# Four modulated layers of selective scans and attention over a batch

A Trainium2 kernel in raw Bass, and a series of changes to it. Each change is traced through the code, then its result is given.

The kernel runs four layers on 16 batch items, with three state-space scans of 32 units each as its backbone. For every unit, ACT writes decay factors into `ps_da`, PE broadcasts B into `ps_b` (two units at a time), DVE multiplies it into `dbu` and runs `tensor_tensor_scan`, GpSimd multiplies by C, and PE sums the states in `ps_y`. Counting semaphores (`b_full`, `dbu_done`, `da_ready`, `scan_done`, `g_ready`, `g_used`, `y_taken`) order these steps. The rest of the layers is cut into pieces, and `Between` releases those pieces between units when a common `tick` passes their positions. A barrier that clears the semaphores ends each `run`.

## The inputs

The reference program's inputs, by name, type and shape:

~~~text
x: float32 [16, 256, 256]
cond_2048: float32 [16, 512]
cond_1024: float32 [16, 256]
itok_S_0_1023: int32 [256]
mask_BxS_ff1: float32 [16, 256]
mask_BxSx1_fk1: float32 [16, 256, 1]
L0_cond_norm1_g: float32 [256]
L0_cond_norm1_b: float32 [256]
L0_cond_norm2_g: float32 [256]
L0_cond_norm2_b: float32 [256]
L0_cond_Wx: float32 [512, 256]
L0_cond_bx: float32 [512]
L0_cond_Wz: float32 [512, 256]
L0_cond_bz: float32 [512]
L0_cond_Wf: float32 [256, 512]
L0_cond_bf: float32 [256]
L0_cond_Wada: float32 [768, 512]
L0_cond_bada: float32 [768]
L0_cond_Wc1: float32 [512, 512]
L0_cond_bc1: float32 [512]
L0_cond_Wc2: float32 [512, 512]
L0_cond_bc2: float32 [512]
L0_cond_Wdbc1: float32 [96, 512]
L0_cond_Wdt1: float32 [512, 64]
L0_cond_bdt1: float32 [512]
L0_cond_Alog1: float32 [512, 16]
L0_cond_Dp1: float32 [512]
L0_cond_Wdbc2: float32 [96, 512]
L0_cond_Wdt2: float32 [512, 64]
L0_cond_bdt2: float32 [512]
L0_cond_Alog2: float32 [512, 16]
L0_cond_Dp2: float32 [512]
L1_cond_W_ada: float32 [512, 768]
L1_cond_b_ada: float32 [768]
L1_cond_gamma: float32 [256]
L1_cond_beta: float32 [256]
L1_cond_W_in: float32 [256, 1024]
L1_cond_conv_w: float32 [512, 1, 4]
L1_cond_conv_b: float32 [512]
L1_cond_W_xp: float32 [512, 96]
L1_cond_W_dt: float32 [64, 512]
L1_cond_b_dt: float32 [512]
L1_cond_A_log: float32 [512, 16]
L1_cond_D_param: float32 [512]
L1_cond_W_out: float32 [512, 256]
L2_cond_norm_w: float32 [256]
L2_cond_norm_b: float32 [256]
L2_cond_q_w: float32 [256, 256]
L2_cond_q_b: float32 [256]
L2_cond_k_w: float32 [256, 256]
L2_cond_k_b: float32 [256]
L2_cond_v_w: float32 [256, 256]
L2_cond_v_b: float32 [256]
L2_cond_emb_w: float32 [512, 512]
L2_cond_emb_b: float32 [512]
L2_cond_sb_norm_w: float32 [256]
L2_cond_sb_norm_b: float32 [256]
L2_cond_out_w: float32 [256, 256]
L2_cond_out_b: float32 [256]
L3_cond_ln_w: float32 [256]
L3_cond_ln_b: float32 [256]
L3_cond_Wq: float32 [256, 256]
L3_cond_bq: float32 [256]
L3_cond_Wk: float32 [256, 256]
L3_cond_bk: float32 [256]
L3_cond_Wv: float32 [256, 256]
L3_cond_bv: float32 [256]
L3_cond_W_emb: float32 [512, 512]
L3_cond_b_emb: float32 [512]
L3_cond_ln2_w: float32 [256]
L3_cond_ln2_b: float32 [256]
L3_cond_W_out: float32 [256, 256]
L3_cond_b_out: float32 [256]
~~~

## The kernel

This version passes the check below. Parts that the changes do not touch are left out, as marked.

~~~python
from contextlib import ExitStack
import numpy as np
import concourse.bass as bass
from concourse import mybir
F32 = mybir.dt.float32
I32 = mybir.dt.int32
ALU = mybir.AluOpType
ACT = mybir.ActivationFunctionType
AX = mybir.AxisListType
P = 128
B, T, D = 16, 256, 256
E, N, R = 512, 16, 64
TB, DB, EB = T // P, D // P, E // P
CT = 4
C2 = 2 * D
CB_ = C2 // P
H2, DH2 = 16, D // 16
HPB = 4
H3, DH3 = 8, D // 8
EPS = 1e-5
NEG = 1e6
HALF = EB // 2
UNITS = (EB // HALF) * N
LAG = 4
RESET = 1e37
ADAW = [3 * D, 3 * D, 2 * D, 2 * D]
NADA = sum(ADAW)
WEIGHTS = dict(wx=(DB, E), wf=(EB, D), wdlt0=(EB, R), wbc0=(EB, 2 * N), wdlt1=(EB, R), wbc1=(EB, 2 * N),
# ... lines 29 to 31 left out
COLUMNS = dict(n2g=DB, n2b=DB, bx=EB, bz=EB, bc0=EB, bc1=EB, bdt0=EB, bdt1=EB, bdt2=EB,
# ... lines 33 to 35 left out
BIASROWS = ["bf", "bv2", "bo2", "bq3", "bv3", "bo3"]
NORMROWS = 8
CHUNK = 4
CHUNKS = N // CHUNK
NDBU, NHST, NG, NSC = 2, 3, 2, 3
def offsets(widths):
    at, out = 0, {}
    for name, w in widths.items():
        out[name] = (at, w)
        at += w
    return out, at
WOFF, WTOT = offsets({k: a * b for k, (a, b) in WEIGHTS.items()})
COFF, CTOT = offsets(COLUMNS)
SEMS = """
# ... lines 50 to 65 left out
def build(nc, dram, out):
    with ExitStack() as ctx:
        def sb(name, shape, dt=F32):
            return ctx.enter_context(nc.sbuf_tensor(name, shape, dt))
        def ps(name, shape):
            return ctx.enter_context(nc.psum_tensor(name, shape, F32))
        S = {n: ctx.enter_context(nc.semaphore(n)) for n in SEMS}
# ... lines 73 to 75 left out
        mod_rows = nc.dram_tensor("mod_rows", (B, 4 * D), F32, kind="Internal").ap()
        c_rows = nc.dram_tensor("c_rows", (3, N, T), F32, kind="Internal").ap()
        W = sb("weights", [P, WTOT])
        w = {k: W[:, WOFF[k][0]:WOFF[k][0] + a * b].rearrange("p (k m) -> p k m", k=a)
             for k, (a, b) in WEIGHTS.items()}
        CO = sb("columns", [P, CTOT])
# ... lines 82 to 100 left out
        def bank(k, m=None):
            return ps_w[:, k, :] if m is None else ps_w[:, k, :].rearrange("p (a n) -> p a n", a=m)
        pair = ps_v[:, :].rearrange("p (a n) -> p a n", a=2)
        with ExitStack() as pro:
            def sbp(name, shape, dt=F32):
                return pro.enter_context(nc.sbuf_tensor(name, shape, dt))
# ... lines 107 to 119 left out
            with nc.Block() as block:
# ... lines 121 to 127 left out
                ALL_LOADED = 16 * len(loads)
                @block.sync
                def _(sp):
                    for dst, src in loads:
                        sp.dma_start(dst, src).then_inc(S["loaded"], 16)
                    sp.wait_ge(S["rows_ready"], 1)
                    sp.dma_start(mod_rows, rows[:, 0:4, :].rearrange("b r d -> b (r d)")).then_inc(S["rows_stored"], 16)
                    sp.wait_ge(S["rows_stored"], 16)
# ... lines 136 to 138 left out
                    def done(ins):
                        nonlocal n
                        n += 1
                        ins.then_inc(S["pool_chain"], 1)
                        pool.wait_ge(S["pool_chain"], n)
# ... lines 144 to 207 left out
                def _(dve):
                    n = 0
                    def done(ins):
                        nonlocal n
                        n += 1
                        ins.then_inc(S["dve_chain"], 1)
                        dve.wait_ge(S["dve_chain"], n)
# ... lines 215 to 226 left out
                    for layer, (lo, dst) in enumerate(zip(where, (0, 4, 6, 8))):
                        sc = lo + (D if layer < 2 else 0)
                        sh = lo + (0 if layer < 2 else D)
                        gain, shift = norm_rows[:, 2 * layer, :], norm_rows[:, 2 * layer + 1, :]
                        nc.vector.scalar_tensor_tensor(out=rows[:, dst, :], in0=mods[:, sc:sc + D], scalar=1.0,
# ... lines 232 to 241 left out
                    nc.vector.tensor_tensor(z1b[:, :], ps_y[:, 0, 0:EB], c["bc0"], ALU.add)
                    nc.vector.tensor_tensor(z2b[:, :], ps_y[:, 0, EB:2 * EB], c["bc1"], ALU.add).then_inc(S["foldb_done"], 1)
                    dve.wait_ge(S["cols_full"], 1)
                    nc.vector.tensor_copy(mod_cols[:, :, :].rearrange("p q b -> p (q b)"),
                                          ps_b[:, 0:6 * DB * B]).then_inc(S["cols_taken"], 1)
                    dve.wait_ge(S["alog_exp"], 3)
                    a = acoef[:, :, :, :].rearrange("p s e n -> p (s e n)")
                    nc.vector.tensor_scalar(a, a, -1.0, None, ALU.mult).then_inc(S["alog_done"], 1)
                    dve.wait_ge(S["gather_ready"], TB)
                    dve.wait_ge(S["foldb_done"], 1)
                    dve.wait_ge(S["cols_taken"], 1)
                    dve.wait_ge(S["alog_done"], 1)
                    dve.wait_ge(S["fold_taken"], 4)
            nc.multi_engine_barrier(list(mybir.ALL_ENGINES), sems_to_clear=all_sems)
        u_s = [sb(f"u{s}", [P, EB, T]) for s in range(3)]
        delta = [sb(f"delta{s}", [P, EB, T]) for s in range(3)]
        du = [sb(f"du{s}", [P, EB, T]) for s in range(3)]
        bcm = [sb(f"bcm{s}", [P, TB, 2 * N]) for s in range(3)]
        dlt = sb("dlt", [R, T])
        ct = sb("ct", [N, T])
        c_bc = sb("c_bc", [P, N, T])
        dbu = sb("dbu", [P, NDBU, 2, HALF, T])
        hst = sb("hst", [P, NHST, HALF, T])
        g = sb("g", [P, NG, HALF, T])
        yt = [u[:, :, :].rearrange("p e t -> p (e t)").rearrange("p (h t c) -> p h t c", h=2, t=TB) for u in u_s]
        x0 = sb("x0", [P, TB, D])
        x1 = sb("x1", [P, TB, D])
        xr = sb("xr", [P, TB, D])
        x2 = sb("x2", [P, TB, D])
        xa = sb("xa", [P, TB, D])
        xn = sb("xn", [P, TB, D])
        xT = sb("xT", [P, DB, T])
        rows_bc = sb("rows_bc", [P, 3, D])
        gate1 = sb("gate1", [P, D])
        act_x = sb("act_x", [P, EB, T])
        act_z = sb("act_z", [P, EB, T])
        yg = sb("yg", [P, EB, T])
        xm = sb("xm", [P, EB, CT - 1 + T])
        acc = yg
        soft = xm[:, :, 0:T]
        tmp = sb("tmp", [P, TB, D])
        cols1 = sb("cols1", [P, 2 * DB])
        cols23 = sb("cols23", [P, 4 * DB])
        masks = sb("masks", [P, 2 * TB])
        st = sb("stats", [P, 4, TB, 6])
        mv = sb("mv", [P, 4, TB, 2])
        nrm = sb("nrm", [P, 4, 6, TB])
        xn_x = sb("xn_x", [P, TB, D])
        xT_x = sb("xT_x", [P, DB, T])
        qT = sb("qT", [P, EB, T])
        kT = sb("kT", [P, EB, T])
        v2 = sb("v2", [P, TB, H2, DH2 + 1])
        pr = sb("pr", [P, NSC, TB, T])
        mx = sb("mx", [P, 2, 2, TB])
        pT = sb("pT", [P, 2, TB, T])
        rec = sb("rec", [P, 2, TB, H2 // 2])
        yv = sb("yv", [P, TB, D])
        maskrow = sb("maskrow", [P, T])
        keymask = sb("keymask", [P, T])
        r3 = sb("r3", [P, 4, 16])
        bd = sb("bd", [P, DB, P])
        kmax = sb("kmax", [P, 4, DB])
        class Chain:
            def __init__(self, eng, sem):
                self.eng, self.sem, self.n = eng, sem, 0
            def mark(self, ins):
                self.n += 1
                ins.then_inc(self.sem, 1)
                return self.n
            def done(self, ins):
                self.eng.wait_ge(self.sem, self.mark(ins))
        class Scans:
            def __init__(self, order):
                self.order = order
                self.units = UNITS * len(order)
            def at(self, u):
                return self.order[u // UNITS][0], u % UNITS // N, u % N
            def begins(self, eng, u):
                if u % UNITS == 0 and self.order[u // UNITS][1]:
                    eng.wait_ge(S["prep_done"], self.order[u // UNITS][1])
            def tensor(self, pe, tick):
                self.broadcast_b(pe, 0)
                for u in range(self.units + LAG):
                    if u % 2 == 0 and u + 2 < self.units:
                        self.broadcast_b(pe, u + 2)
                    if u >= LAG:
                        self.sum_states(pe, u - LAG)
                    tick(u)
            def broadcast_b(self, pe, u):
                self.begins(pe, u)
                s, _, n = self.at(u)
                if u >= 2:
                    pe.wait_ge(S["dbu_done"], u // 2)
                for j in range(2):
                    for t in range(TB):
                        last = nc.tensor.matmul(ps_b[:, j * T + t * P:j * T + (t + 1) * P],
                                                bcm[s][:, t, n + j:n + j + 1].broadcast_to([P, P]), ident[:, :],
                                                is_transpose=True, start=True, stop=True)
                last.then_inc(S["b_full"], 1)
            def sum_states(self, pe, u):
                s, hh, n = self.at(u)
                if n == 0:
                    if u >= N:
                        pe.wait_ge(S["y_taken"], u // N)
                    for t in range(TB):
                        for e in range(HALF):
                            last = nc.tensor.matmul(ps_y[:, t, e * P:(e + 1) * P],
                                                    u_s[s][:, hh * HALF + e, t * P:(t + 1) * P], ident[:, :],
                                                    is_transpose=True, start=(t == 0 and e == 0), stop=False,
                                                    skip_group_check=True)
                pe.wait_ge(S["g_ready"], u + 1)
                for t in range(TB):
                    for e in range(HALF):
                        last = nc.tensor.matmul(ps_y[:, t, e * P:(e + 1) * P],
                                                g[:, u % NG, e, t * P:(t + 1) * P], ident[:, :],
                                                is_transpose=True, start=False, stop=(n == N - 1),
                                                skip_group_check=True)
                last.then_inc(S["g_used"], 1)
            def scalar(self, act, tick):
                for u in range(self.units + LAG):
                    if u < self.units:
                        self.begins(act, u)
                        s, hh, n = self.at(u)
                        if u >= 2:
                            act.wait_ge(S["scan_done"], u - 1)
                        for e in range(HALF):
                            eb = hh * HALF + e
                            last = nc.scalar.activation(ps_da[:, u % 2, e, :], delta[s][:, eb, :], ACT.Exp,
                                                        scale=acoef[:, s, eb, n:n + 1])
                        last.then_inc(S["da_ready"], 1)
                    v = u - LAG
                    if v >= 0 and v % N == N - 1:
                        s, hh, _ = self.at(v)
                        act.wait_ge(S["g_used"], v + 1)
                        nc.scalar.activation(yt[s][:, hh, :, :], ps_y[:, :, :], ACT.Copy).then_inc(S["y_taken"], 1)
                    tick(u)
            def with_b(self, dve, u):
                s, hh, _ = self.at(u)
                dve.wait_ge(S["b_full"], u // 2 + 1)
                if u >= 2 * NDBU:
                    dve.wait_ge(S["scan_done"], u - 2 * NDBU + 2)
                nc.vector.tensor_tensor(dbu[:, u // 2 % NDBU, :, :, :],
                                        du[s][:, hh * HALF:(hh + 1) * HALF, :].unsqueeze(1).broadcast_to([P, 2, HALF, T]),
                                        ps_b[:, :].rearrange("p (j t) -> p j t", j=2).unsqueeze(2)
                                        .broadcast_to([P, 2, HALF, T]), ALU.mult).then_inc(S["dbu_done"], 1)
            def vector(self, dve, tick):
                self.with_b(dve, 0)
                for u in range(self.units):
                    if u % 2 == 0:
                        if u + 2 < self.units:
                            self.with_b(dve, u + 2)
                        dve.wait_ge(S["dbu_done"], u // 2 + 1)
                    s, _, _ = self.at(u)
                    dve.wait_ge(S["da_ready"], u + 1)
                    if u >= NHST:
                        dve.wait_ge(S["g_ready"], u - NHST + 1)
                    def line(a):
                        a = a.rearrange("p e t -> p (e t)")
                        return a[:, HALF * T - 1::-1] if s == 1 else a
                    nc.vector.tensor_tensor_scan(line(hst[:, u % NHST, :, :]), line(ps_da[:, u % 2, :, :]),
                                                 line(dbu[:, u // 2 % NDBU, u % 2, :, :]), 0.0, ALU.mult,
                                                 ALU.add).then_inc(S["scan_done"], 1)
                    tick(u)
                for u in range(self.units, self.units + LAG):
                    tick(u)
            def gpsimd(self, pool):
                for u in range(self.units):
                    n = u % N
                    if u % UNITS < N and n % CHUNK == 0:
                        pool.wait_ge(S[f"c_in_{n // CHUNK}"], 16 * (u // UNITS + 1))
                    pool.wait_ge(S["scan_done"], u + 1)
                    if u >= NG:
                        pool.wait_ge(S["g_used"], u - NG + 1)
                    nc.gpsimd.tensor_tensor(g[:, u % NG, :, :], hst[:, u % NHST, :, :],
                                            c_bc[:, n, :].unsqueeze(1).broadcast_to([P, HALF, T]),
                                            ALU.mult).then_inc(S["g_ready"], 1)
                pool.wait_ge(S["y_taken"], 2 * len(self.order))
                pool.wait_ge(S["g_used"], self.units)
            def sync(self, sp, tick):
                for j in range(CHUNKS):
                    self.load_c(sp, 0, j)
                for u in range(self.units + LAG):
                    k, v = divmod(u - N - CHUNK, UNITS)
                    if v % CHUNK == 0 and v // CHUNK < CHUNKS and 0 <= k < len(self.order) - 1:
                        if v == 0 and self.order[k + 1][1]:
                            sp.wait_ge(S["c_stored"], 16 * self.order[k + 1][1])
                        sp.wait_ge(S["g_ready"], k * UNITS + N + v + CHUNK)
                        self.load_c(sp, k + 1, v // CHUNK)
                    tick(u)
            def load_c(self, sp, k, j):
                sp.dma_start(c_bc[:, j * CHUNK:(j + 1) * CHUNK, :].rearrange("p n t -> p (n t)"),
                             c_rows[self.order[k][0], j * CHUNK:(j + 1) * CHUNK, :].rearrange("n t -> (n t)")
                             .partition_broadcast(P)).then_inc(S[f"c_in_{j}"], 16)
                self.loads[j] = k + 1
            loads = [0] * CHUNKS
            def wait_c(self, sp):
                for j in range(CHUNKS):
                    if self.loads[j]:
                        sp.wait_ge(S[f"c_in_{j}"], 16 * self.loads[j])
        def norm(ch, slot, src, scale_shift):
            ve = nc.vector
            for t in range(TB):
                last = ch.mark(ve.bn_stats(st[:, slot, t, :], src[:, t, :]))
            ch.eng.wait_ge(ch.sem, last)
            for t in range(TB):
                last = ch.mark(ve.bn_aggr(mv[:, slot, t, :], st[:, slot, t, :]))
            ch.eng.wait_ge(ch.sem, last)
            k = nrm[:, slot, :, :]
            ch.done(ve.tensor_scalar(k[:, 0, :], mv[:, slot, :, 1], EPS, None, ALU.add))
            ch.mark(ve.tensor_scalar(k[:, 1, :], k[:, 0, :], -0.5, None, ALU.mult))
            ch.done(ve.tensor_scalar(k[:, 2, :].bitcast(I32), k[:, 0, :].bitcast(I32), -0.5, 1597463007.0,
                                     ALU.mult, ALU.add))
            a, b = 2, 3
            for _ in range(3):
                ch.done(ve.tensor_tensor(k[:, 4, :], k[:, a, :], k[:, a, :], ALU.mult))
                ch.done(ve.tensor_tensor(k[:, 5, :], k[:, 4, :], k[:, 1, :], ALU.mult))
                ch.done(ve.scalar_tensor_tensor(out=k[:, b, :], in0=k[:, 5, :], scalar=1.5, in1=k[:, a, :],
                                                op0=ALU.add, op1=ALU.mult))
                a, b = b, a
            for t in range(TB):
                last = scale_shift(t, mv[:, slot, t, 0:1], k[:, a, t:t + 1])
            return last
        def plain(src, dst):
            def go(t, mean, inv):
                return nc.vector.tensor_scalar(dst[:, t, :], src[:, t, :], mean, inv, ALU.subtract, ALU.mult)
            return go
        def turn(src, dst, full):
            for d in range(DB):
                for t in range(TB):
                    last = nc.tensor.matmul(dst[:, d, t * P:(t + 1) * P], src[:, t, d * P:(d + 1) * P],
                                            ident[:, :], is_transpose=True, start=True, stop=True)
            last.then_inc(full, 1)
        def project(dst, weight, m0, m, rhs, kb):
            for k in range(kb):
                last = nc.tensor.matmul(dst, weight[:, k, m0:m0 + m], rhs[:, k, :], start=(k == 0), stop=(k == kb - 1))
            return last
        def to_tokens(dst, lhs, t, weight, kb, bias=None):
            for k in range(kb):
                last = nc.tensor.matmul(dst, lhs[:, k, t * P:(t + 1) * P], weight[:, k, :], start=(k == 0),
                                        stop=(bias is None and k == kb - 1))
            if bias is not None:
                last = nc.tensor.matmul(dst, ones[R:R + 1, :], brow[0:1, BIASROWS.index(bias), :], start=False, stop=True)
            return last
# ... lines 485 to 524 left out
        def prep_vector(dve, ch, s, r, edge, t0):
            bdt = (c["bdt0"], c["bdt1"], c["bdt2"])[s]
            for k in range(2):
                dve.wait_ge(S["dt_full"], 2 * r + k + 1)
                for j in range(2):
                    eb = 2 * k + j
                    last = nc.vector.tensor_scalar(soft[:, eb, :], pair[:, j, :], bdt[:, eb:eb + 1], 30.0,
                                                   ALU.add, ALU.min)
                last.then_inc(S["sp_clip"], 1)
                for j in range(2):
# ... lines 535 to 539 left out
            dve.wait_ge(S["sp_log"], r + 1)
            ch.done(nc.vector.tensor_tensor(delta[s][:, :, :], delta[s][:, :, :], soft, ALU.max))
            ch.done(nc.vector.tensor_tensor(du[s][:, :, :], delta[s][:, :, :], u_s[s][:, :, :], ALU.mult))
            yield t0 + 6
# ... lines 544 to 548 left out
        def prep_sync(sp, scans, s, r):
            sp.wait_ge(S["ct_sb"], r + 1)
            if scans:
                scans.wait_c(sp)
            sp.dma_start(c_rows[s], ct[:, :]).then_inc(S["c_stored"], 16)
            sp.wait_ge(S["c_stored"], 16 * (r + 1))
        def l0_pre_sync(sp, b):
            sp.dma_start(x0[:, :, :], dram["x"][bass.ds(b, 1)].rearrange("b (k p) d -> p (b k) d", p=P)).then_inc(S["x_in"], 16)
            sp.dma_start(rows_bc[:, :, :].rearrange("p r d -> p (r d)"),
                         mod_rows[bass.ds(b, 1), 0:3 * D].rearrange("b d -> (b d)").partition_broadcast(P)).then_inc(S["row_in"], 16)
# ... lines 559 to 561 left out
            def modulate(t, mean, inv):
                ch.done(nc.vector.scalar_tensor_tensor(out=tmp[:, t, :], in0=x0[:, t, :], scalar=mean,
                                                       in1=rows_bc[:, 0, :], op0=ALU.subtract, op1=ALU.mult))
                return nc.vector.scalar_tensor_tensor(out=xa[:, t, :], in0=tmp[:, t, :], scalar=inv,
                                                      in1=rows_bc[:, 1, :], op0=ALU.mult, op1=ALU.add)
# ... lines 567 to 614 left out
        def take_z(act, k):
            act.wait_ge(S["z_full"], k + 1)
            for j in range(2):
                eb = 2 * (k % 2) + j
                last = nc.scalar.activation(u_s[k // 2][:, eb, :], pair[:, j, :], ACT.Identity,
                                            bias=(z1b, z2b)[k // 2][:, eb:eb + 1])
            last.then_inc(S["z_sb"], 1)
        def l0_post_tensor(pe, t0):
            pe.wait_ge(S["y_taken"], 4)
            for k in range(2):
                if k == 1:
                    pe.wait_ge(S["yg_0"], 1)
                for j in range(2):
                    for t in range(TB):
                        for s in range(2):
                            last = nc.tensor.matmul(pair[:, j, t * P:(t + 1) * P],
                                                    yt[s][:, k, t, j * P:(j + 1) * P], ident[:, :], is_transpose=True,
                                                    start=(j == 0 and t == 0 and s == 0), stop=(s == 1),
                                                    skip_group_check=True)
                last.then_inc(S["yb_full_0"], 1)
# ... lines 635 to 753 left out
        def l1_post_scalar(act, t0):
            act.wait_ge(S["o_full_1"], 1)
            nc.scalar.activation(tmp[:, :, :], pair, ACT.Copy).then_inc(S["o_sb_1"], 1)
            yield t0 + 4
        def l1_post_vector(dve, ch, t0):
            for k in range(2):
                dve.wait_ge(S["yb_full_1"], k + 1)
                nc.vector.tensor_tensor(yg[:, 2 * k:2 * k + 2, :], pair, act_z[:, 2 * k:2 * k + 2, :],
                                        ALU.mult).then_inc(S["yg_1"], 1)
                yield t0 + 1 + 3 * k
            dve.wait_ge(S["gate_in"], 16)
            dve.wait_ge(S["og_full_1"], 1)
            ch.done(nc.vector.tensor_tensor(x2[:, :, :], pair, gate1[:, :].unsqueeze(1).broadcast_to([P, TB, D]),
                                            ALU.mult))
            nc.vector.tensor_tensor(x2[:, :, :], x2[:, :, :], xr[:, :, :], ALU.add).then_inc(S["res_1"], 1)
            dve.wait_ge(S["res_1"], 1)
        def l1_post_sync(sp, b):
            sp.dma_start(gate1[:, :], mod_rows[bass.ds(b, 1), 3 * D:4 * D].rearrange("b d -> (b d)")
                         .partition_broadcast(P)).then_inc(S["gate_in"], 16)
        def tail_tensor(pe, weight, bias, yn, yt_full, yt_sb, h_full, res, t0):
            pe.wait_ge(yn, 1)
            turn(xn_x, bank(0, DB), yt_full)
            yield t0 + 3
            pe.wait_ge(yt_sb, 1)
            for t in range(TB):
                last = to_tokens(bank(1, TB)[:, t, :], xT_x, t, weight, DB, bias)
            last.then_inc(h_full, 1)
            yield t0 + 5
            pe.wait_ge(res, 1)
            yield t0 + 5
        def tail_scalar(act, k, yt_full, yt_sb, t0):
            act.wait_ge(yt_full, 1)
            for d in range(DB):
                last = nc.scalar.activation(xT_x[:, d, :], bank(0, DB)[:, d, :], ACT.Silu,
                                            scale=cols23[:, k * DB + d:k * DB + d + 1],
                                            bias=cols23[:, (k + 1) * DB + d:(k + 1) * DB + d + 1])
            last.then_inc(yt_sb, 1)
            yield t0 + 3
        def tail_vector(dve, ch, slot, yn, h_full, res, t0):
            norm(ch, slot, yv, plain(yv, xn_x)).then_inc(yn, 1)
            yield t0 + 4
            dve.wait_ge(h_full, 1)
            nc.vector.tensor_tensor(x2[:, :, :], bank(1, TB), x2[:, :, :], ALU.add).then_inc(res, 1)
            dve.wait_ge(res, 1)
            yield t0 + 5
        def l2_tensor(pe, t0):
# ... lines 800 to 817 left out
            for h in range(H2 + 3):
# ... lines 819 to 837 left out
                if h >= 3:
# ... lines 839 to 843 left out
                    for q in range(TB):
                        for m in range(TB):
                            last = nc.tensor.matmul(o[:, q, :], pT[:, v % 2, m, q * P:(q + 1) * P], v2[:, m, v, :],
                                                    start=(m == 0 and q == 0 and v % 8 == 0), stop=(m == TB - 1),
                                                    skip_group_check=True)
                    last.then_inc(S["o_full_2"], 1)
# ... lines 850 to 886 left out
        def self_copy(act, v):
            act.wait_ge(S["pt_full"], v + 1)
            if v >= 2:
                act.wait_ge(S["o_full_2"], v - 1)
            nc.scalar.activation(pT[:, v % 2, :, :], bank(1, TB), ACT.Copy).then_inc(S["pt_sb"], 1)
        def l2_vector(dve, ch, b, t0):
# ... lines 893 to 909 left out
            for h in range(H2):
# ... lines 911 to 915 left out
                for q in range(TB):
                    last = ch.mark(nc.vector.tensor_scalar(pr[:, h % NSC, q, :], bank(0, TB)[:, q, :],
                                                           0.0, None, ALU.add, ALU.max,
                                                           accum_out=mx[:, h % 2, 0, q:q + 1]))
                dve.wait_ge(S["dve_chain"], last)
# ... lines 921 to 927 left out
        def take_heads(dve, ch, half):
            dve.wait_ge(S["o_full_2"], (half + 1) * H2 // 2)
            o = bank(2, TB).rearrange("p q (h l) -> p q h l", l=32)
            for q in range(TB):
                last = ch.mark(nc.vector.reciprocal(rec[:, half, q, :].unsqueeze(2), o[:, q, :, DH2:DH2 + 1]))
            dve.wait_ge(S["dve_chain"], last)
            for q in range(TB):
                last = ch.mark(nc.vector.tensor_tensor(
                    yv[:, q, half * P:(half + 1) * P].rearrange("p (h l) -> p h l", l=DH2), o[:, q, :, 0:DH2],
                    rec[:, half, q, :].unsqueeze(2).broadcast_to([P, H2 // 2, DH2]), ALU.mult))
            dve.wait_ge(S["dve_chain"], last)
            nc.vector.engine_nop().then_inc(S["o_taken_2"], 1)
# ... lines 940 to 999 left out
            for k in range(2):
                act.wait_ge(S["qk3_t"], k + 1)
                nc.scalar.activation(pT[:, k, :, :], bank(1 + k, 2), ACT.Copy).then_inc(S["qk3_sb"], 1)
            yield t0 + 14
            yield from tail_scalar(act, 2, S["yt_full_3"], S["yt_sb_3"], t0 + 12)
        def l3_vector(dve, ch, t0):
            dve.wait_ge(S["mask_in"], 16)
            ch.done(nc.vector.tensor_scalar(maskrow[:, :], maskrow[:, :], 1.0, NEG, ALU.subtract, ALU.mult))
            norm(ch, 1, x2, plain(x2, xn_x)).then_inc(S["xn_d"], 1)
            yield t0 + 4
            dve.wait_ge(S["qkv_full"], 1)
            q = bank(1).rearrange("p (g l) -> p g l", l=DH3)
            ch.done(nc.vector.tensor_reduce(r3[:, 0, :], q, AX.X, ALU.max))
            nc.vector.tensor_tensor(pr[:, 0, :, :].rearrange("p t (h l) -> p (t h) l", l=DH3), q,
                                    r3[:, 0, :].unsqueeze(2).broadcast_to([P, TB * H3, DH3]),
                                    ALU.subtract).then_inc(S["q_sub"], 1)
            yield t0 + 5
            dve.wait_ge(S["qkv_full"], 2)
            for d in range(DB):
                last = ch.mark(nc.vector.scalar_tensor_tensor(
                    out=pr[:, 1, d, :], in0=bank(2, DB)[:, d, :], scalar=c["bk3"][:, d:d + 1], in1=maskrow[:, :],
                    op0=ALU.add, op1=ALU.add))
            dve.wait_ge(S["dve_chain"], last)
            ch.done(nc.vector.tensor_reduce(kmax[:, 0, :], pr[:, 1, :, :], AX.X, ALU.max))
            nc.vector.tensor_scalar(kmax[:, 1, :], kmax[:, 0, :], -1.0, None, ALU.mult).then_inc(S["k_sub"], 1)
            yield t0 + 7
            dve.wait_ge(S["q_exp"], 1)
            ch.done(nc.vector.tensor_reduce(r3[:, 1, :], pr[:, 0, :, :].rearrange("p t (h l) -> p (t h) l", l=DH3),
                                            AX.X, ALU.add))
            ch.mark(nc.vector.reciprocal(r3[:, 2, :], r3[:, 1, :]))
            dve.wait_ge(S["k_exp"], DB)
            ch.done(nc.vector.reciprocal(kmax[:, 3, :], kmax[:, 2, :]))
            yield t0 + 10
            dve.wait_ge(S["bd_full"], 1)
            for d in range(DB):
                nc.vector.scalar_tensor_tensor(out=bd[:, d, :], in0=bank(0)[:, d * P:(d + 1) * P],
                                               scalar=kmax[:, 3, d:d + 1], in1=blockmask[:, :], op0=ALU.mult,
                                               op1=ALU.mult).then_inc(S["bd_sb"], 1)
            yield t0 + 12
            dve.wait_ge(S["y3_full"], 1)
            ch.done(nc.vector.tensor_tensor(yv[:, :, :].rearrange("p t (h l) -> p (t h) l", l=DH3),
                                            bank(1).rearrange("p (g l) -> p g l", l=DH3),
                                            r3[:, 2, :].unsqueeze(2).broadcast_to([P, TB * H3, DH3]), ALU.mult))
            yield t0 + 12
            yield from tail_vector(dve, ch, 2, S["yn_3"], S["h_full_3"], S["res_3"], t0 + 12)
        def l2_sync(sp, b):
            sp.dma_start(keymask[:, :], dram["mask2"][bass.ds(b, 1), :].rearrange("b d -> (b d)")
                         .partition_broadcast(P)).then_inc(S["key_in"], 16)
        def l3_sync(sp, b):
            sp.dma_start(maskrow[:, :], dram["mask3"][bass.ds(b, 1), :].rearrange("b d -> (b d)")
                         .partition_broadcast(P)).then_inc(S["mask_in"], 16)
        v3 = v2[:, :, :, :].rearrange("p t h l -> p (t h l)")[:, 0:TB * D].rearrange("p (t d) -> p t d", t=TB)
        act_chain = [None]
        STAGES = dict(l0_post=(4, 0, 0, 0, 0), l0_pre=(16, 4, 4, 1, 0), prep1=(7, 0, 0, 2, 1),
                      l1_post=(6, 0, 3, 0, 0), l1_pre=(15, 1, 1, 0, 0),
                      l2=(32, 1, 2, 0, 0), l3=(17, 1, 2, 0, 0))
        TENSOR, SCALAR, VECTOR, SYNC = 1, 2, 3, 4
        def run(order, *groups):
            scans = Scans(order) if order else None
            names = [name for _, _, stages in groups for name, _ in stages]
            preps = [n for n in names if n in ("prep1", "l1_pre", "l0_pre")]
            count = {n: r for r, n in enumerate(preps)}
            def pieces(stages, table, engine):
                t0 = 0
                for name, b in stages:
                    if name in table:
                        yield t0 + STAGES[name][engine]
                        yield from table[name](b, t0)
                    t0 += STAGES[name][0]
            class Between:
                def __init__(self, table, engine):
                    self.gens = [pieces(stages, table, engine) for _, _, stages in groups]
                    self.next = [next(gen, None) for gen in self.gens]
                def __call__(self, u):
                    for k, (first, last, stages) in enumerate(groups):
                        total = sum(STAGES[name][0] for name, _ in stages)
                        tick = min(total, (u - first + 1) * total // (last - first)) if u >= first else 0
                        while self.next[k] is not None and self.next[k] < tick:
                            self.next[k] = next(self.gens[k], None)
                def finish(self):
                    for gen in self.gens:
                        for _ in gen:
                            pass
            with nc.Block() as block:
                @block.sync
                def _(sp):
                    def l0_pre_sync_(b, t0):
                        if "l0_post" in names:
                            sp.wait_ge(S["res_0"], 1)
                        l0_pre_sync(sp, b)
                        yield t0 + 8
                        prep_sync(sp, scans, 0, count["l0_pre"])
                        sp.wait_ge(S["x_in"], 16)
                        sp.wait_ge(S["row_in"], 16)
                    def l1_post_sync_(b, t0):
                        l1_post_sync(sp, b)
                        yield t0 + 5
                        sp.wait_ge(S["gate_in"], 16)
                    def prep1_sync_(b, t0):
                        prep_sync(sp, scans, 1, count["prep1"])
                        yield t0 + 1
                    def l1_pre_sync_(b, t0):
                        yield t0 + 9
                        prep_sync(sp, scans, 2, count["l1_pre"])
                    def l2_sync_(b, t0):
                        l2_sync(sp, b)
                        yield t0 + 4
                        sp.wait_ge(S["key_in"], 16)
                    def l3_sync_(b, t0):
                        l3_sync(sp, b)
                        yield t0 + 16
                        sp.wait_ge(S["mask_in"], 16)
                        sp.wait_ge(S["res_3"], 1)
                        sp.dma_start(out[bass.ds(b, 1)].rearrange("b (k p) d -> p (b k) d", p=P),
                                     x2[:, :, :]).then_inc(S["out_done"], 16)
                        sp.wait_ge(S["out_done"], 16)
                    between = Between({"l0_pre": l0_pre_sync_, "prep1": prep1_sync_, "l1_post": l1_post_sync_,
                                       "l1_pre": l1_pre_sync_, "l2": l2_sync_, "l3": l3_sync_}, SYNC)
                    if scans:
                        scans.sync(sp, between)
                    between.finish()
                    if scans:
                        scans.wait_c(sp)
                @block.tensor
                def _(pe):
                    between = Between({"l0_post": lambda b, t0: l0_post_tensor(pe, t0),
                                       "l0_pre": lambda b, t0: l0_pre_tensor(pe, count["l0_pre"], t0),
                                       "prep1": lambda b, t0: prep_tensor(pe, 1, count["prep1"], t0),
                                       "l1_post": lambda b, t0: l1_post_tensor(pe, t0),
                                       "l1_pre": lambda b, t0: l1_pre_tensor(pe, count["l1_pre"], t0),
                                       "l2": lambda b, t0: l2_tensor(pe, t0), "l3": lambda b, t0: l3_tensor(pe, t0)}, TENSOR)
                    if scans:
                        scans.tensor(pe, between)
                    between.finish()
                @block.scalar
                def _(act):
                    act_chain[0] = Chain(act, S["act_chain"])
                    between = Between({"l0_pre": lambda b, t0: l0_pre_scalar(act, count["l0_pre"], t0),
                                       "prep1": lambda b, t0: prep_scalar(act, 1, count["prep1"], t0),
                                       "l1_post": lambda b, t0: l1_post_scalar(act, t0),
                                       "l1_pre": lambda b, t0: l1_pre_scalar(act, count["l1_pre"], t0),
                                       "l2": lambda b, t0: l2_scalar(act, t0), "l3": lambda b, t0: l3_scalar(act, t0)}, SCALAR)
                    if scans:
                        scans.scalar(act, between)
                    between.finish()
                @block.vector
                def _(dve):
                    ch = Chain(dve, S["dve_chain"])
                    between = Between({"l0_post": lambda b, t0: l0_post_vector(dve, ch, t0),
                                       "l0_pre": lambda b, t0: l0_pre_vector(dve, ch, count["l0_pre"], t0),
                                       "prep1": lambda b, t0: prep_vector(dve, ch, 1, count["prep1"], T - 1, t0),
                                       "l1_post": lambda b, t0: l1_post_vector(dve, ch, t0),
                                       "l1_pre": lambda b, t0: l1_pre_vector(dve, ch, b, count["l1_pre"], t0),
                                       "l2": lambda b, t0: l2_vector(dve, ch, b, t0), "l3": lambda b, t0: l3_vector(dve, ch, t0)},
                                      VECTOR)
                    if scans:
                        scans.vector(dve, between)
                    between.finish()
                if scans:
                    @block.gpsimd
                    def _(pool):
                        scans.gpsimd(pool)
            nc.multi_engine_barrier(list(mybir.ALL_ENGINES), sems_to_clear=all_sems)
        FIRST, SECOND, THIRD = (0, 0), (1, 1), (2, 2)
        END = 2 * UNITS + LAG
        LAST = 3 * UNITS
        def early(*stages):
            return (0, 26, [*stages, ("prep1", None)])
        def iteration(i, late):
            run([FIRST, SECOND, THIRD], early(("l1_post", i - 2)), (26, 60, [("l1_pre", i - 1)]),
                (16, LAST, [("l2", i - 2), ("l3", i - 2)]), (END, LAST, late))
# ... lines 1171 to 1181 left out
    def blocks(m):
        k, n = m.shape
        return m.reshape(k // P, P, n).transpose(1, 0, 2).reshape(P, -1)
    def spread(m):
        k = m.shape[0]
        out = np.zeros((k, H2, 32), m.dtype)
        out[:, :, :DH2] = m.reshape(k, H2, DH2)
        return out.reshape(k, H2 * 32)
    def column(v):
        return v.reshape(-1, P).T
    def states(m):
        return m.reshape(EB, P, -1).transpose(1, 0, 2).reshape(P, -1)
# ... lines 1194 to 1233 left out
def kernel(**inputs):
# ... lines 1235 to 1238 left out
    for name, a in pack(inputs).items():
        a = np.ascontiguousarray(a)
        arrays[f"in_{name}_dram"] = a
        dram[name] = nc.dram_tensor(f"in_{name}_dram", a.shape, mybir.dt.from_np(a.dtype), kind="ExternalInput").ap()
    out = nc.dram_tensor("out_0_dram", (B, T, D), F32, kind="ExternalOutput").ap()
# ... lines 1244 to 1247 left out
~~~

## The check

Each version is built for the chip and then run in the instruction-level simulator with its race detector on. The run must end, and the outputs must be finite and agree with the reference within bounds. A version can fail by a data race (a PSUM bank conflict among them), a semaphore race, a deadlock, NaN or inf, wrong values, a read of memory that it has not written, or a refusal by the build. The simulator fills memory that was never written with NaN and refuses most reads of bytes that still belong to an earlier tile.

## Change 1, to the kernel above

~~~diff
--- before.py
+++ after.py
@@ -388,9 +388,9 @@
                 self.with_b(dve, 0)
                 for u in range(self.units):
                     if u % 2 == 0:
-                        if u + 2 < self.units:
-                            self.with_b(dve, u + 2)
                         dve.wait_ge(S["dbu_done"], u // 2 + 1)
+                    if u % 2 == 1 and u + 1 < self.units:
+                        self.with_b(dve, u + 1)
                     s, _, _ = self.at(u)
                     dve.wait_ge(S["da_ready"], u + 1)
                     if u >= NHST:
~~~

The change moves the in-loop `with_b` call in `vector` from the start of each even unit to odd units, just before the scan, where it prepares unit `u + 1`. Two things are to be checked: whether the `scan_done` wait in `with_b` still protects the `dbu` slot being rewritten, and whether `broadcast_b` can always obtain its `dbu_done` count without a DVE step that itself waits for PE.

In its new place `with_b(dve, u + 1)` serves an even unit w = u + 1 and writes slot `w // 2 % NDBU`. With `NDBU` at 2, that slot last held the pair w - 4, w - 3. The `scan_done` wait inside asks for w - 2, which covers scans 0 to w - 3. Scans w - 2 and w - 1 read the other slot. Scans through w - 2 are already issued, so the count arrives, and unit w still waits for `dbu_done` of w // 2 + 1 before it reads.

In unit w PE calls `broadcast_b(pe, w + 2)`, which needs the increment of `with_b(w)`, now in DVE's unit w - 1. What newly precedes it is scan w - 2, whose `da_ready` w - 1 and `g_ready` w - 4 need nothing from PE past its unit w - 2, and DVE's `tick(w - 2)`. `Between` computes the same `tick` for PE, and PE has finished its own `tick(w - 2)` by then. The printed positions put sources first: `tail_tensor` gives `h_full` after `t0 + 3`, `tail_vector` waits after `t0 + 4`.

If PE waits in `tick(w - 1)` for DVE, `with_b(w)` needs `b_full` w // 2 + 1, given in PE's unit w - 2, and the `scan_done` count above. No circle closes.

Verdict: it passes the check.

Result: the version passed the check.

## Change 2, to the kernel above

~~~diff
--- before.py
+++ after.py
@@ -388,8 +388,6 @@
                 self.with_b(dve, 0)
                 for u in range(self.units):
                     if u % 2 == 0:
-                        if u + 2 < self.units:
-                            self.with_b(dve, u + 2)
                         dve.wait_ge(S["dbu_done"], u // 2 + 1)
                     s, _, _ = self.at(u)
                     dve.wait_ge(S["da_ready"], u + 1)
@@ -401,6 +399,8 @@
                     nc.vector.tensor_tensor_scan(line(hst[:, u % NHST, :, :]), line(ps_da[:, u % 2, :, :]),
                                                  line(dbu[:, u // 2 % NDBU, u % 2, :, :]), 0.0, ALU.mult,
                                                  ALU.add).then_inc(S["scan_done"], 1)
+                    if u % 2 == 0 and u + 2 < self.units:
+                        self.with_b(dve, u + 2)
                     tick(u)
                 for u in range(self.units, self.units + LAG):
                     tick(u)
~~~

The change moves `with_b(dve, u + 2)` in `vector` from before the scan of each even unit to after it, ahead of `tick(u)`. Two things are to be checked: whether the `dbu_done` wait at each even unit covers the `dbu` slot which that scan reads, and whether the `b_full` count that `with_b` needs is reachable while PE waits on DVE pieces.

For even u, the scan reads slot `u // 2 % NDBU`, which `with_b(u)` filled in unit u - 2, or before the loop for u = 0. `dve.wait_ge(S["dbu_done"], u // 2 + 1)` still stands before the scan, and u // 2 + 1 calls have been issued by then, one per pair. The Trainium skill, page "VectorE: DVE Perf Modes", says the DRAIN does not make a read after a write on this engine safe and names a semaphore as one cure, and this is that wait. The moved call writes the other slot, last read by scans u - 2 and u - 1. It waits for `scan_done` of u, so both have ended.

The moved call needs `b_full` of u // 2 + 2, which PE gives in `broadcast_b(pe, u + 2)` of its unit u, ahead of its own `tick(u)`. That broadcast needs `dbu_done` of u // 2 + 1, given in DVE's unit u - 2 before `tick(u - 2)`, or before the loop for u = 0. When a PE piece waits for DVE inside `tick(u)`, that `b_full` count has therefore already been given.

The scan now goes first with its waits for `da_ready` u + 1 and `g_ready` u - 2. Neither count depends on the product of pair u + 2.

Verdict: it passes the check.

Result: the version passed the check.

## Change 3, to the kernel above

This one passes the check and is taken as given; a later change starts from it.

~~~diff
--- before.py
+++ after.py
@@ -310,6 +310,7 @@
                 return self.n
             def done(self, ins):
                 self.eng.wait_ge(self.sem, self.mark(ins))
+        OFF = {1: 0, 2: 0, 3: -0.5, 4: 0}
         class Scans:
             def __init__(self, order):
                 self.order = order
@@ -1068,12 +1069,13 @@
                     t0 += STAGES[name][0]
             class Between:
                 def __init__(self, table, engine):
+                    self.engine = engine
                     self.gens = [pieces(stages, table, engine) for _, _, stages in groups]
                     self.next = [next(gen, None) for gen in self.gens]
                 def __call__(self, u):
                     for k, (first, last, stages) in enumerate(groups):
                         total = sum(STAGES[name][0] for name, _ in stages)
-                        tick = min(total, (u - first + 1) * total // (last - first)) if u >= first else 0
+                        tick = max(0, min(total, int((u - first + 1 + OFF[self.engine]) * total / (last - first)))) if u >= first else 0
                         while self.next[k] is not None and self.next[k] < tick:
                             self.next[k] = next(self.gens[k], None)
                 def finish(self):
~~~

## Change 4, on top of change 3

~~~diff
--- before.py
+++ after.py
@@ -310,7 +310,7 @@
                 return self.n
             def done(self, ins):
                 self.eng.wait_ge(self.sem, self.mark(ins))
-        OFF = {1: 0, 2: 0, 3: -0.5, 4: 0}
+        OFF = {1: -0.4, 2: 0, 3: 0, 4: 0}
         class Scans:
             def __init__(self, order):
                 self.order = order
~~~

The change sets the tensor engine's offset in `OFF` to -0.4 and returns the vector engine's to 0. Two things are to be checked: whether PE can pass the `g_ready` and `dbu_done` waits ahead of a piece while DVE waits for that piece, and whether it can pass its `y_taken` and `g_ready` waits while ACT waits for that piece.

At unit u + 1 PE's `tick` is computed from u - first + 1.6, above the u - first + 1 that DVE and ACT use at unit u. A PE piece is thus at most one unit late. Let DVE stand in `tick(u)` until PE's `tick(u + 1)`. Scans 0 to u are issued. PE's unit u + 1 calls `sum_states` for u - 3, which needs `g_ready` u - 2. Pool makes it from scan u - 3 and `g_used` u - 4, which PE gave in unit u - 1. If u + 1 is even, `broadcast_b(pe, u + 3)` needs `dbu_done` (u + 3) // 2, given by `with_b(u + 1)` in DVE's unit u - 1.

Let ACT stand in `tick(u)`. It has given `da_ready` u + 1, so scan u - 3 has its input and `g_ready` u - 2 follows. `y_taken` matters when u - 3 = 16m: PE needs m. ACT makes that copy for v = 16m - 1 in unit u, before `tick(u)`, after `g_used` 16m from PE's unit u.

In the other direction, PE's pieces ask in the same unit or one unit later for what DVE and ACT release at offset 0.

Verdict: it passes the check.

Result: the version passed the check.

## Change 5, to the kernel above

~~~diff
--- before.py
+++ after.py
@@ -401,6 +401,8 @@
                     nc.vector.tensor_tensor_scan(line(hst[:, u % NHST, :, :]), line(ps_da[:, u % 2, :, :]),
                                                  line(dbu[:, u // 2 % NDBU, u % 2, :, :]), 0.0, ALU.mult,
                                                  ALU.add).then_inc(S["scan_done"], 1)
+                    if u % 2 == 0 and u + 2 < self.units:
+                        self.with_b(dve, u + 2)
                     tick(u)
                 for u in range(self.units, self.units + LAG):
                     tick(u)
~~~

The change adds a call of `with_b(dve, u + 2)` after the scan of each even unit in `vector`, alongside the existing call before it. Two things are to be checked: whether the `dbu_done` count that `broadcast_b` waits for means that every read of that pair in `ps_b` has finished, and whether each `dbu` slot holds its own pair's product when `tensor_tensor_scan` reads it.

`with_b` adds one to `dbu_done` per call, and every pair from 2 on now has two calls. `broadcast_b(pe, 4)` waits for `u // 2` = 2. `with_b(dve, 0)` and the first `with_b(dve, 2)` give that count, while the second `with_b(dve, 2)` has yet to read `ps_b`. No line orders the overwrite behind that read.

In DVE's unit 0 the first `with_b(dve, 2)` waits for `b_full` 2 and writes `dbu` slot 1. The next wait, `dve.wait_ge(S["dbu_done"], u // 2 + 1)`, asks for 1, which covers only the call for pair 0. Scan 0 follows. The second call asks again for `b_full` 2, already met; since 2 is below `2 * NDBU` = 4, it has no `scan_done` wait. It writes slot 1 with nothing having waited for `dbu_done` 2.

These two writes of `dbu` are unordered whatever PE does: both stand in DVE's unit 0, while the overwrite of `ps_b` also needs PE in its unit 2. On a chip the two writes alone would store equal products, but the overwrite could put pair 4's values in slot 1. The result is a data race.

Verdict: it fails with a data race.

Result: the version failed with a data race.

~~~text
RaceCondition: Single-core race (core 0)
WRITE(dbu) without proper synchronization with prior op WRITE(dbu) which is DVE instruction #78, but this WRITE is only synchronized with DVE instructions through #77.
Prior Instruction I-1403 : DVE TensorTensor wait:S[b_full]>=2 out=[dt.float32@dbu_set+1024:[[2048, 128], [1, 1024]]] in=[dt.float32@du0_set:[[1024, 128], [0, 2], [1, 512]], dt.float32@ps_b_set:[[512, 128], [256, 2], [0, 2], [1, 256]]] op=AluOpType.mult  update:S[dbu_done]++1
Current Instruction I-1408 : DVE TensorTensor wait:S[b_full]>=2 out=[dt.float32@dbu_set+1024:[[2048, 128], [1, 1024]]] in=[dt.float32@du0_set:[[1024, 128], [0, 2], [1, 512]], dt.float32@ps_b_set:[[512, 128], [256, 2], [0, 2], [1, 256]]] op=AluOpType.mult  update:S[dbu_done]++1
~~~
